# Pool engine: filler work in the source-row gather loop, with its scratch tile in SBUF

A Trainium2 kernel in raw Bass, reviewed for correctness before it was run.

## The reference

~~~python
import numpy as np
import jax
import jax.numpy as jnp
def _softmax(x, axis=-1):
    return jax.nn.softmax(x, axis=axis)
def _gelu(x):
    return jax.nn.gelu(x, approximate=True)
def _silu(x):
    return jax.nn.silu(x)
def _sigmoid(x):
    return jax.nn.sigmoid(x)
def _layernorm(x, axis=-1, eps=1e-05):
    m = jnp.mean(x, axis=axis, keepdims=True)
    v = jnp.var(x, axis=axis, keepdims=True)
    return (x - m) / jnp.sqrt(v + eps)
def _scatter_add(tgt, idx, src, axis=0):
    return tgt.at[idx].add(src)
def _segment_sum(src, seg, n):
    return jax.ops.segment_sum(src, seg, n)
kernel_name = 'mk_gnn_preln_d1_gnn_r8_afa90a'
def setup_inputs(seed: int=0):
    np.random.seed(seed)
    _w = jnp.asarray
    def _rec_inputs():
        import jax
        import jax.numpy as jnp
        _gk = jax.random.key(seed)
        x = -0.0005121 + 1.001 * jax.random.normal(jax.random.fold_in(_gk, 1), (6250, 64), jnp.float32)
        _s = jax.random.randint(jax.random.fold_in(_gk, 2), (100000,), 0, 6250, jnp.int32)
        _d = jax.random.randint(jax.random.fold_in(_gk, 3), (100000,), 0, 6250, jnp.int32)
        _loop = jnp.arange(6250, dtype=jnp.int32)
        src = jnp.concatenate([_s, _d, _loop])
        dst = jnp.concatenate([_d, _s, _loop])
        _o = jnp.argsort(dst, stable=True)
        src = src[_o]
        dst = dst[_o]
        edge_attr_32 = -9.77346e-05 + 0.999888 * jax.random.normal(jax.random.fold_in(_gk, 12), (206250, 32), jnp.float32)
        return (x, src, dst, edge_attr_32)
    x, src, dst, edge_attr_32 = _rec_inputs()
    def _L0_gnn_setup():
        import jax, jax.numpy as jnp
        import numpy as np
        N_NODES = 6250
        N_EDGES = 200000
        NODE_DIM = 64
        EDGE_DIM = 32
        UNITS = 64
        def _glorot(key, shape):
            fan_in, fan_out = (shape[0], shape[1])
            lim = jnp.sqrt(6.0 / (fan_in + fan_out))
            return jax.random.uniform(key, shape, jnp.float32, -lim, lim)
        key = jax.random.key(seed)
        ks = jax.random.split(key, 16)
        msg_in = 2 * NODE_DIM + EDGE_DIM
        upd_in = NODE_DIM + UNITS
        return {'node_features': jax.random.normal(ks[0], (N_NODES, NODE_DIM), jnp.float32), 'edge_features': jax.random.normal(ks[1], (N_EDGES, EDGE_DIM), jnp.float32), 'senders': jax.random.randint(ks[2], (N_EDGES,), 0, N_NODES, jnp.int32), 'receivers': jnp.sort(jax.random.randint(ks[3], (N_EDGES,), 0, N_NODES, jnp.int32)), 'W1': _glorot(ks[4], (msg_in, UNITS)), 'b1': jnp.zeros((UNITS,), jnp.float32), 'W2': _glorot(ks[5], (UNITS, UNITS)), 'b2': jnp.zeros((UNITS,), jnp.float32), 'Wa1': _glorot(ks[6], (msg_in, UNITS)), 'ba1': jnp.zeros((UNITS,), jnp.float32), 'Wa2': _glorot(ks[7], (UNITS, 1)), 'ba2': jnp.zeros((1,), jnp.float32), 'Wu1': _glorot(ks[8], (upd_in, UNITS)), 'bu1': jnp.zeros((UNITS,), jnp.float32), 'Wu2': _glorot(ks[9], (UNITS, UNITS)), 'bu2': jnp.zeros((UNITS,), jnp.float32)}
    _L0_gnn_all = _L0_gnn_setup()
    _L0_gnn_in = {k: v for k, v in _L0_gnn_all.items() if k in ('W1', 'b1', 'W2', 'b2', 'Wa1', 'ba1', 'Wa2', 'ba2', 'Wu1', 'bu1', 'Wu2', 'bu2')}
    del _L0_gnn_all
    return {'x': x, 'src': src, 'dst': dst, 'edge_attr_32': edge_attr_32, 'L0_gnn_W1': _L0_gnn_in['W1'], 'L0_gnn_b1': _L0_gnn_in['b1'], 'L0_gnn_W2': _L0_gnn_in['W2'], 'L0_gnn_b2': _L0_gnn_in['b2'], 'L0_gnn_Wa1': _L0_gnn_in['Wa1'], 'L0_gnn_ba1': _L0_gnn_in['ba1'], 'L0_gnn_Wa2': _L0_gnn_in['Wa2'], 'L0_gnn_ba2': _L0_gnn_in['ba2'], 'L0_gnn_Wu1': _L0_gnn_in['Wu1'], 'L0_gnn_bu1': _L0_gnn_in['bu1'], 'L0_gnn_Wu2': _L0_gnn_in['Wu2'], 'L0_gnn_bu2': _L0_gnn_in['bu2']}
def reference(x, src, dst, edge_attr_32, L0_gnn_W1, L0_gnn_b1, L0_gnn_W2, L0_gnn_b2, L0_gnn_Wa1, L0_gnn_ba1, L0_gnn_Wa2, L0_gnn_ba2, L0_gnn_Wu1, L0_gnn_bu1, L0_gnn_Wu2, L0_gnn_bu2):
    import jax
    import jax.numpy as jnp
    def _L0_gnn_ref(node_features, edge_features, senders, receivers, W1, b1, W2, b2, Wa1, ba1, Wa2, ba2, Wu1, bu1, Wu2, bu2):
        import jax, jax.numpy as jnp
        import numpy as np
        N_NODES = 6250
        N_EDGES = 200000
        NODE_DIM = 64
        EDGE_DIM = 32
        UNITS = 64
        def _glorot(key, shape):
            fan_in, fan_out = (shape[0], shape[1])
            lim = jnp.sqrt(6.0 / (fan_in + fan_out))
            return jax.random.uniform(key, shape, jnp.float32, -lim, lim)
        act = jax.nn.swish
        msg_in = jnp.concatenate([node_features[senders], node_features[receivers], edge_features], axis=-1)
        messages = act(msg_in @ W1 + b1) @ W2 + b2
        att_logits = act(msg_in @ Wa1 + ba1) @ Wa2 + ba2
        att = jax.nn.softmax(att_logits, axis=0)
        messages = messages * att
        aggregated = jax.ops.segment_sum(messages, receivers, num_segments=node_features.shape[0])
        upd_in = jnp.concatenate([node_features, aggregated], axis=-1)
        return act(upd_in @ Wu1 + bu1) @ Wu2 + bu2
    h = jnp.maximum(_layernorm(x, axis=-1), 0.0)
    x = x + _L0_gnn_ref(h, edge_attr_32, src, dst, L0_gnn_W1, L0_gnn_b1, L0_gnn_W2, L0_gnn_b2, L0_gnn_Wa1, L0_gnn_ba1, L0_gnn_Wa2, L0_gnn_ba2, L0_gnn_Wu1, L0_gnn_bu1, L0_gnn_Wu2, L0_gnn_bu2)
    return x
_drawn_inputs = setup_inputs
def setup_inputs(seed=0):
    import zlib
    import numpy as np
    out = dict(_drawn_inputs(seed))
    spreads = {'L0_gnn_b1': (0.0, 2.0),
     'L0_gnn_b2': (0.0, 2.0),
     'L0_gnn_ba1': (0.0, 0.8),
     'L0_gnn_bu1': (0.0, 0.1),
     'L0_gnn_bu2': (0.0, 0.1)}
    factors = {'edge_attr_32': 8.0,
     'L0_gnn_W1': 8.0,
     'L0_gnn_W2': 8.0,
     'L0_gnn_Wa1': 8.0,
     'L0_gnn_Wa2': 8.0}
    for name, (base, spread) in spreads.items():
        noise = np.random.default_rng([zlib.crc32(name.encode()), seed]).standard_normal(out[name].shape)
        drawn = base * np.exp(spread * noise) if base else spread * noise
        out[name] = jnp.asarray(drawn.astype(out[name].dtype))
    for name, factor in factors.items():
        out[name] = (out[name] * factor).astype(out[name].dtype)
    return out
~~~

## The kernel before

This version passed the check below.

Parts that the change does not touch are left out, as marked.

~~~python
import concourse.bass as bass
from concourse import mybir
from contextlib import ExitStack
N_EDGES = 206250
EDGE_TILES = 20
F32 = mybir.dt.float32
I32 = mybir.dt.int32
ALU = mybir.AluOpType
ACT = mybir.ActivationFunctionType
AX = mybir.AxisListType
def build(nc, x, src, dst, dst_row, efT, W1, b1, W2, b2, Wa1, ba1, Wa2, ba2, Wu1, bu1, Wu2, bu2, out):
    N, D = x.shape
    DE, C = efT.shape
    U = W2.shape[0]
    E = N_EDGES
    P = 128
    H2 = 2 * U
    U1 = U + 1
    TG = EDGE_TILES
    GE = TG * P
    NG = -(-C // GE)
    LAST = NG - 1
    TQ = 4
    NQ = TG // TQ
    TL = (C - LAST * GE) // P
    DUP = C - E
    WIN = P - DE
    NT = -(-N // P)
    NP = NT * P
    LT = N - (NT - 1) * P
    NBT = 4
    NB = NT // NBT
    NPAIR = (NT + 1) // 2
    UT = 8
    UB = NT // UT
    RING = 6
    ACT_ODD = 6
    assert NT == NB * NBT + 1 and NT == UB * UT + 1 and NG % 2 == 1 and NB == 12
    assert 0 <= DUP < P and TL % TQ == 0 and TL > 2 * TQ and src.shape == (P, C // P)
    assert H2 == P and 2 * D == P and U == D and DE * TQ == P
    PIECES = [(0, 4 * NBT), (4 * NBT, 8 * NBT), (8 * NBT, NT)]
    EPS = 1e-5
    LOW = -3.0e38
    p_tab = nc.dram_tensor("p_tab", (N, H2), F32).ap()
    q_tab = nc.dram_tensor("q_tab", (N, H2), F32).ap()
    ctx = ExitStack()
    with ctx:
        def sb(name, shape, dt=F32):
            return ctx.enter_context(nc.sbuf_tensor(name, shape, dt))
        def sem(name):
            return ctx.enter_context(nc.semaphore(name))
        def flat(t):
            return t[:].rearrange("p a b -> p (a b)")
        ident = sb("ident", [P, P])
        iota = sb("iota", [P, P])
        row_no = sb("row_no", [P, 1])
        ones = sb("ones", [P, P])
        tile0 = sb("tile0", [P, NT])
        mask = sb("mask", [P, TL])
        w_p = sb("w_p", [P, H2])
        w_q = sb("w_q", [P, H2])
        b_q = sb("b_q", [P, H2])
        wa2 = sb("wa2", [P, U])
        ba2c = sb("ba2c", [P, 1])
        w2e = sb("w2e", [U1, U])
        wu1d = sb("wu1d", [P, P])
        wu1a = sb("wu1a", [U, U])
        wu2d = sb("wu2d", [P, P])
        bu1c = sb("bu1c", [P, 1])
        bu2b = sb("bu2b", [P, D])
        x_sb = sb("x_sb", [P, NT, D])
        hP = sb("hP", [P, NPAIR * P])
        stat = sb("stat", [P, 6, NT])
        first_i = sb("first_i", [1, NG], I32)
        first_f = sb("first_f", [1, NG])
        base_f = sb("base_f", [1, NG])
        base_i = sb("base_i", [1, NG], I32)
        base = sb("base", [P, NG])
        row_of = sb("row_of", [P, NG])
        back = sb("back", [1, NG])
        bad = sb("bad", [P, 3])
        last_neg = sb("last_neg", [P, 1])
        wsum = sb("wsum", [P, 2])
        zp = sb("zp", [P, 1])
        w2T = sb("w2T", [U, U1])
        ww = sb("ww", [U1, U])
        wws = sb("wws", [U1, U])
        bad1 = sb("bad1", [1, 4])
        flag = sb("flag", [1, 1], I32)
        src_all = sb("src_all", [P, C // P], I32)
        src_i = sb("src_i", [P, TG], I32)
        dst_g = sb("dst_g", [P, TG], I32)
        dst_b = sb("dst_b", [WIN, TG * P], I32)
        rel = sb("rel", [P, C // P])
        rel_g = sb("rel_g", [P, 2, TG])
        q_win = sb("q_win", [P, 2, H2])
        p_rows = sb("p_rows", [P, 2, TG * H2])
        hot = sb("hot", [P, TG * WIN])
        comb = sb("comb", [P, 2, TG * P])
        s2 = sb("s2", [P, 2, TG, 2 * U1])
        prod = sb("prod", [P, 3 * TQ, U])
        lg = sb("lg", [P, TG])
        lgb = sb("lgb", [P, 4 * TG])
        qmax = sb("qmax", [32, 1])
        qmaxB = sb("qmaxB", [32, 32])
        top = sb("top", [32, 1])
        pmax = sb("pmax", [P, 1])
        gmax = sb("gmax", [1, 1])
        neg_max = sb("neg_max", [P, NG])
        fade = sb("fade", [P, 2])
        v = sb("v", [P, TG, U1])
        acc = sb("acc", [U1, NP])
        ref = sb("ref", [U1, NP])
        zall = sb("zall", [P, 1])
        rz = sb("rz", [P, 1])
        s2_all = s2[:].rearrange("p a t u -> p (a t u)")
        dst_i = s2_all[:, 0:C // P].bitcast(I32)
        rows = s2_all[:, C // P:C // P + RING * NBT * H2].rearrange("p (a t u) -> p a t u", a=RING, t=NBT)
        xc = flat(p_rows)[:, 0:2 * NPAIR * D].rearrange("p (t d) -> p t d", d=D)
        sq = flat(comb)[:, 0:NT * D].rearrange("p (t d) -> p t d", d=D)
        su = flat(p_rows)[:, 0:2 * UT * D].rearrange("p (a n) -> p a n", a=2)
        y = s2_all[:, 0:2 * UT * D].rearrange("p (a t d) -> p a t d", a=2, t=UT)
        hot_g = s2[:, 1].rearrange("p t u -> p (t u)")[:, 0:TG * P].rearrange("p (t n) -> p t n", t=TG)
        bank = [ctx.enter_context(nc.psum_tensor(f"bank{i}", [P, 512], F32)) for i in range(8)]
        ps_z = bank[0:NQ]
        ps_small = bank[5]
        ps_part = bank[6]
        ps_w = ps_small[:, 2 * P:2 * P + TG]
        iota_c = bank[7][:, 0:P]
        wa2c = bank[7][:, P:P + U]
        bu2c = bank[7][:, 2 * P:2 * P + D]
        ps_hT = bank[0:2]
        ps_p = [[bank[2], bank[3]], [bank[4], bank[6]]]
        ps_ww = bank[5]
        ps_u = [bank[3], bank[4], bank[0], bank[1], bank[2], bank[5], bank[3]]
        ps_zall = bank[7][:, 2 * P + D:2 * P + D + 1]
        ps_y = [bank[6], bank[7]]
        (zeroed, blank, ident_ok, const_ok, w_ld, w_ld2, first_ld, x_ok, low_ok, dve_step) = (
            sem(n) for n in ("zeroed", "blank", "ident_ok", "const_ok", "w_ld", "w_ld2", "first_ld", "x_ok", "low_ok", "dve_step"))
        xc_ok, sq_ok, std_ok, ww_done, ww_ok, scale_ok = (
            sem(n) for n in ("xc_ok", "sq_ok", "std_ok", "ww_done", "ww_ok", "scale_ok"))
        x_ld = [sem(f"x_ld{h}") for h in range(len(PIECES))]
        (base_ok, baseB_done, baseB_ok, var_ok, hn_ok, hT_done, h_ok, p_done, p_act, p_dve, q_done, q_ok) = (
            sem(n) for n in ("base_ok", "baseB_done", "baseB_ok", "var_ok", "hn_ok", "hT_done", "h_ok",
                             "p_done", "p_act", "p_dve", "q_done", "q_ok"))
        row_st = [sem(f"row_st{i}") for i in range(RING)]
        ef_ld = [sem("ef_ld0"), sem("ef_ld1")]
        src_ld = [sem("src_ld0"), sem("src_ld1")]
        dst_ld, dst_b_ld = sem("dst_ld"), sem("dst_b_ld")
        win_ld = [sem("win_ld0"), sem("win_ld1")]
        gath = [[sem(f"gath{a}{q}") for q in range(NQ)] for a in range(2)]
        (row_ok, rel_ok, hot_ok, abs_ok, comb_ok) = (sem(n) for n in ("row_ok", "rel_ok", "hot_ok", "abs_ok", "comb_ok"))
        tile_ok = sem("tile_ok")
        (z_done, z_ok, silu_ok, s_ok, lg_ok, qmax_ok, qmaxB_ok, top_ok, negm_ok) = (
            sem(n) for n in ("z_done", "z_ok", "silu_ok", "s_ok", "lg_ok", "qmax_ok", "qmaxB_ok", "top_ok", "negm_ok"))
        (w_ok, wm_ok, v_ok, part_done, acc_ok, ref_ok) = (
            sem(n) for n in ("w_ok", "wm_ok", "v_ok", "part_done", "acc_ok", "ref_ok"))
        (bad_ok, misfit_ok, flag_ok) = (sem(n) for n in ("bad_ok", "misfit_ok", "flag_ok"))
        (ws_ok, zp_ok, refx_ok, scaled_ok, zall_done, zall_ok, rz_ok) = (
            sem(n) for n in ("ws_ok", "zp_ok", "refx_ok", "scaled_ok", "zall_done", "zall_ok", "rz_ok"))
        (u_done, su_ok, y_done, y_ok) = (
            sem(n) for n in ("u_done", "su_ok", "y_done", "y_ok"))
        out_st = [sem("out_st0"), sem("out_st1")]
        (g_start, g_ld, g_gath, g_z, g_zok, g_th, g_pmax, g_maxT, g_gmax, g_maxB, g_negm, g_w, g_v, g_hot, g_part,
         g_acc, g_step) = (
            sem("g_" + n) for n in ("start", "ld", "gath", "z", "zok", "th", "pmax", "maxT", "gmax", "maxB", "negm",
                                    "w", "v", "hot", "part", "acc", "step"))
        turn = sem("turn")
        g_acc0, g_dve, g_silu, g_rel = sem("g_acc0"), sem("g_dve"), sem("g_silu"), sem("g_rel")
        g_zp, g_zall, g_zsum, g_rz, g_scale = (sem("g_" + n) for n in ("zp", "zall", "zsum", "rz", "scale"))
        def wait(eng, s, n):
            if not (isinstance(n, int) and n <= 0):
                eng.wait_ge(s, n)
        def groups(eng, body):
            for g in range(NG):
                body(g, g % 2)
        def tiles_of(b):
            return NBT if b < NB else 1
        def units(b):
            return UT if b < UB else 1
        def rows_of(b):
            return P if b < UB else U
        def by_act(b):
            return 2 * max(0, min(b + 1, ACT_ODD)) + max(0, b + 1 - ACT_ODD)
        def by_dve(b):
            return max(0, min(b + 1, NB) - ACT_ODD)
        def written_before(i):
            return 16 * (i // RING)
        def rows_stored(eng, fills):
            for k in range(RING):
                eng.wait_ge(row_st[k], 16 * len(range(k, fills, RING)))
        def is_last(g):
            return isinstance(g, int) and g == LAST
        def following(g):
            return tuple(g + k if not isinstance(g, int) or g + k <= LAST else None for k in (1, 2))
        def tiles(g):
            return TL if is_last(g) else TG
        def per(a, g, n):
            return (g - a) * (n // 2) + n
        def halves(t):
            return t.rearrange("p (t h u) -> p t h u", t=TQ, h=2)
        def silu_rows(a, q):
            return s2[:, a, q * TQ:(q + 1) * TQ, :].rearrange("p t (h u) -> p t h u", h=2)[:, :, :, 0:U]
        def load_window(eng, g, a):
            node = eng.value_load(base_i[0:1, bass.ds(g, 1)], min_val=0, max_val=N - WIN)
            eng.dma_start(q_win[0:WIN, a, :], q_tab[bass.ds(node, WIN), :]).then_inc(win_ld[a], 16)
        def load_ef(eng, g, a, s):
            T = tiles(g)
            eng.dma_start(comb[WIN:P, a, 0:T * P], efT[:, bass.ds(g * GE, T * P)]).then_inc(s, 16)
        def load_dst_b(eng, g):
            T = tiles(g)
            eng.dma_start(dst_b[:, 0:T * P], dst_row[:, bass.ds(g * GE, T * P)].broadcast_to([WIN, T * P])).then_inc(dst_b_ld, 16)
        x_t = x[0:(NT - 1) * P, :].rearrange("(t p) d -> p t d", p=P)
        p_t = p_tab[0:(NT - 1) * P, :].rearrange("(t p) d -> p t d", p=P)
        q_t = q_tab[0:(NT - 1) * P, :].rearrange("(t p) d -> p t d", p=P)
        out_t = out[0:(NT - 1) * P, :].rearrange("(t p) d -> p t d", p=P)
        WS = 16 * (2 * 2 + 4 + 2 + 3 + 1 + 4)
        block = ctx.enter_context(nc.Block())
        @block.sync
        def _(sp):
            for h in (0, 2):
                t0, t1 = PIECES[h][0], min(PIECES[h][1], NT - 1)
                sp.dma_start(x_sb[:, t0:t1, :], x_t[:, t0:t1, :]).then_inc(x_ld[h], 16)
            sp.wait_ge(zeroed, 1)
            sp.dma_start(x_sb[0:LT, NT - 1, :], x[(NT - 1) * P:N, :]).then_inc(x_ld[2], 16)
            with nc.allow_non_contiguous_dma(reason="one dst of each group"):
                sp.dma_start(first_i[:, 0:LAST], dst_row[:, 0:LAST * GE].rearrange("a (g e) -> a g e", e=GE)[:, :, 0]).then_inc(first_ld, 16)
            sp.dma_start(first_i[:, LAST:NG], dst_row[:, LAST * GE:LAST * GE + 1]).then_inc(first_ld, 16)
            sp.dma_start(src_all[:, 0:TG], src[:, 0:TG]).then_inc(src_ld[0], 16)
            sp.dma_start(src_all[:, TG:C // P], src[:, TG:C // P]).then_inc(src_ld[1], 16)
            sp.dma_start(dst_i, dst).then_inc(dst_ld, 16)
            load_dst_b(sp, 0)
            for a in range(2):
                sp.dma_start(q_win[WIN:P, a, 0:U], W1[2 * D:2 * D + DE, :]).then_inc(w_ld2, 16)
                sp.dma_start(q_win[WIN:P, a, U:H2], Wa1[2 * D:2 * D + DE, :]).then_inc(w_ld2, 16)
            sp.dma_start(wa2[:], Wa2.rearrange("a b -> b a").broadcast_to([P, U])).then_inc(w_ld2, 16)
            sp.dma_start(ba2c[:], ba2[None, :].broadcast_to([P, 1])).then_inc(w_ld2, 16)
            sp.dma_start(w2e[0:U, :], W2).then_inc(w_ld2, 16)
            sp.dma_start(w2e[U:U1, :], b2[None, :]).then_inc(w_ld2, 16)
            for j in range(2):
                half = slice(j * D, (j + 1) * D)
                sp.dma_start(bu1c[half, :], bu1[:, None]).then_inc(w_ld2, 16)
            sp.dma_start(b_q[:, 0:U], b1[None, :].broadcast_to([P, U])).then_inc(w_ld2, 16)
            sp.dma_start(b_q[:, U:H2], ba1[None, :].broadcast_to([P, U])).then_inc(w_ld2, 16)
            sp.dma_start(bu2b[:], bu2[None, :].broadcast_to([P, D])).then_inc(w_ld2, 16)
            sp.dma_start(wu1a[:], Wu1[D:D + U, :]).then_inc(w_ld2, 16)
            sp.wait_ge(blank, 3)
            for j in range(2):
                half = slice(j * D, (j + 1) * D)
                sp.dma_start(wu1d[half, half], Wu1[0:D, :]).then_inc(w_ld2, 16)
                sp.dma_start(wu2d[half, half], Wu2).then_inc(w_ld2, 16)
            def store_rows(tab, tab_t, b, i):
                if b < NB:
                    sp.dma_start(tab_t[:, b * NBT:(b + 1) * NBT, :], rows[:, i % RING, :, :]).then_inc(row_st[i % RING], 16)
                else:
                    sp.dma_start(tab[(NT - 1) * P:N, :], rows[0:LT, i % RING, 0, :]).then_inc(row_st[i % RING], 16)
            for b in range(NB + 1):
                sp.wait_ge(p_act, by_act(b))
                wait(sp, p_dve, by_dve(b))
                store_rows(p_tab, p_t, b, b)
            sp.wait_ge(var_ok, 3)
            load_ef(sp, 0, 0, ef_ld[0])
            load_ef(sp, 1, 1, ef_ld[1])
            for b in range(NB + 1):
                sp.wait_ge(q_ok, b + 1)
                store_rows(q_tab, q_t, b, NB + 1 + b)
            sp.wait_ge(base_ok, 1)
            rows_stored(sp, 2 * (NB + 1))
            load_window(sp, 0, 0)
            load_window(sp, 1, 1)
            sp.wait_ge(abs_ok, 2)
            load_dst_b(sp, 1)
            def load_group(g, a):
                nxt2 = following(g)[1]
                if nxt2 is not None:
                    sp.wait_ge(abs_ok, 2 * g + 4)
                    load_dst_b(sp, nxt2)
                    sp.wait_ge(z_done, (g + 1) * NQ)
                    load_ef(sp, nxt2, a, ef_ld[a])
                    load_window(sp, nxt2, a)
            groups(sp, load_group)
            for b in range(UB + 1):
                sp.wait_ge(y_ok, b + 1)
                if b < UB:
                    sp.dma_start(out_t[:, b * UT:(b + 1) * UT, :], y[:, b % 2, :, :]).then_inc(out_st[b % 2], 16)
                else:
                    sp.dma_start(out[(NT - 1) * P:N, :], y[0:LT, b % 2, 0, :]).then_inc(out_st[b % 2], 16)
            sp.wait_ge(out_st[0], 16 * (UB // 2 + 1))
            sp.wait_ge(out_st[1], 16 * (UB // 2))
        @block.gpsimd
        def _(pool):
            nc.gpsimd.memset(x_sb[:, NT - 1, :], 0.0).then_inc(zeroed, 1)
            nc.gpsimd.memset(acc[:], 0.0).then_inc(low_ok, 1)
            nc.gpsimd.memset(ones[:], 1.0).then_inc(const_ok, 1)
            nc.gpsimd.memset(ident[:], 0.0).then_inc(zeroed, 1)
            nc.gpsimd.memset(mask[:], 0.0).then_inc(zeroed, 1)
            nc.gpsimd.memset(xc[:, NT, :], 0.0).then_inc(blank, 1)
            nc.gpsimd.memset(wu1d[:], 0.0).then_inc(blank, 1)
            nc.gpsimd.memset(wu2d[:], 0.0).then_inc(blank, 1)
            nc.gpsimd.iota(iota[:], [[1, P]], base=0, channel_multiplier=0, allow_small_or_imprecise_dtypes=True).then_inc(const_ok, 1)
            nc.gpsimd.iota(row_no[:], [[0, 1]], base=0, channel_multiplier=-1, allow_small_or_imprecise_dtypes=True).then_inc(const_ok, 1)
            pool.wait_ge(zeroed, 3)
            nc.gpsimd.affine_select(out=ident[:], in_=ident[:], compare_op=ALU.not_equal, fill=1.0,
                                    base=0, pattern=[[-1, P]], channel_multiplier=1).then_inc(ident_ok, 1)
            nc.gpsimd.affine_select(out=mask[:], in_=mask[:], compare_op=ALU.is_gt, fill=1.0,
                                    base=DUP, pattern=[[-P, TL]], channel_multiplier=-1).then_inc(const_ok, 1)
            rows_stored(pool, NB + 1)
            def gather(g, a):
                if g < 2:
                    pool.wait_ge(src_ld[g], 16)
                for q in range(tiles(g) // TQ):
                    if g > 1:
                        if q == 3:
                            pool.wait_ge(tile_ok, g - 1)
                        else:
                            pool.wait_ge(z_ok, (g - 2) * NQ + q + 1)
                    for t in range(q * TQ, (q + 1) * TQ):
                        if g > 1 and t == 3 * TQ + 1:
                            pool.wait_ge(z_ok, (g - 2) * NQ + q + 1)
                        pool.indirect_dma_start(p_rows[:, a, t * H2:(t + 1) * H2], None, p_tab,
                                                bass.IndirectOffsetOnAxis(src_all[:, g * TG + t:g * TG + t + 1], 0)).then_inc(gath[a][q], 16)
            groups(pool, gather)
            pool.wait_ge(flag_ok, 1)
            misfit = pool.value_load(flag[0:1, 0:1], min_val=0, max_val=1)
            with pool.If(misfit == 1):
                nc.gpsimd.iota(tile0[:], [[P, NT]], base=0, channel_multiplier=0,
                               allow_small_or_imprecise_dtypes=True).then_inc(g_step, 1)
                def gather_all(g):
                    pool.wait_ge(g_start, g + 1)
                    pool.dma_start(dst_g[:, 0:tiles(g)], dst[:, bass.ds(g * TG, tiles(g))]).then_inc(g_ld, 16)
                    pool.dma_start(src_i[:, 0:tiles(g)], src[:, bass.ds(g * TG, tiles(g))]).then_inc(g_ld, 16)
                    load_ef(pool, g, 0, g_ld)
                    pool.wait_ge(g_ld, (g + 1) * 48)
                    pool.sem_inc(turn, 1)
                    for t in range(tiles(g)):
                        pool.indirect_dma_start(p_rows[:, 0, t * H2:(t + 1) * H2], None, p_tab,
                                                bass.IndirectOffsetOnAxis(src_i[:, t:t + 1], 0)).then_inc(g_gath, 16)
                        pool.indirect_dma_start(p_rows[:, 1, t * H2:(t + 1) * H2], None, q_tab,
                                                bass.IndirectOffsetOnAxis(dst_g[:, t:t + 1], 0)).then_inc(g_gath, 16)
                gather_all(0)
                with pool.Fori(1, LAST) as g:
                    gather_all(g)
                gather_all(LAST)
        @block.scalar
        def _(act):
            t0, t1 = PIECES[1]
            act.dma_start(x_sb[:, t0:t1, :], x_t[:, t0:t1, :]).then_inc(x_ld[1], 16)
            for j in range(2):
                half = slice(j * D, (j + 1) * D)
                act.dma_start(w_p[half, 0:U], W1[0:D, :]).then_inc(w_ld, 16)
                act.dma_start(w_p[half, U:H2], Wa1[0:D, :]).then_inc(w_ld, 16)
                act.dma_start(w_q[half, 0:U], W1[D:2 * D, :]).then_inc(w_ld, 16)
                act.dma_start(w_q[half, U:H2], Wa1[D:2 * D, :]).then_inc(w_ld, 16)
            act.wait_ge(const_ok, 1)
            nc.scalar.activation(rz[:], ones[:, 0:1], ACT.Sqrt)
            def square(h):
                ts = slice(*PIECES[h])
                act.wait_ge(xc_ok, h + 1)
                nc.scalar.activation(sq[:, ts, :], xc[:, ts, :], ACT.Square).then_inc(sq_ok, 1)
            def root(count, t0, t1):
                act.wait_ge(var_ok, count)
                nc.scalar.activation(stat[:, 3, t0:t1], stat[:, 0, t0:t1], ACT.Sqrt).then_inc(std_ok, 1)
            def node_rows(b):
                act.wait_ge(hT_done, b + 1)
                n = (tiles_of(b) + 1) // 2 * P
                nc.scalar.activation(hP[:, 2 * b * P:2 * b * P + n], ps_hT[b % 2][:, 0:n], ACT.Relu).then_inc(h_ok, 1)
            def take_p(b):
                act.wait_ge(p_done, b + 1)
                wait(act, row_st[b % RING], written_before(b))
                for j in range(min(2 if b < ACT_ODD else 1, tiles_of(b))):
                    n = (tiles_of(b) + 1) // 2
                    nc.scalar.activation(rows[:, b % RING, j:tiles_of(b):2, :], ps_p[b % 2][j][:, 0:n * H2].rearrange("p (k u) -> p k u", u=H2),
                                         ACT.Copy).then_inc(p_act, 1)
            square(0)
            square(1)
            root(2, 0, PIECES[1][1])
            node_rows(0)
            for b in range(NB + 1):
                if b < NB:
                    node_rows(b + 1)
                take_p(b)
                if b == 1:
                    square(2)
                if b == 3:
                    root(3, *PIECES[2])
            HALF = [(0, 2 * TQ * P), (2 * TQ * P, TG * P)]
            def one_hot_abs(g, a, k):
                c0, c1 = HALF[k][0], min(HALF[k][1], tiles(g) * P)
                if k == 0:
                    act.wait_ge(dst_b_ld, 16 * (g + 1))
                    wait(act, z_done, (g - 1) * NQ)
                nc.scalar.activation(comb[0:WIN, a, c0:c1], dst_b[:, c0:c1], ACT.Abs, bias=row_of[0:WIN, bass.ds(g, 1)]).then_inc(abs_ok, 1)
            def one_hot_relu(g, a, k):
                c0, c1 = HALF[k][0], min(HALF[k][1], tiles(g) * P)
                act.wait_ge(abs_ok, 2 * g + k + 1)
                nc.scalar.activation(comb[0:WIN, a, c0:c1], comb[0:WIN, a, c0:c1], ACT.Relu, scale=-1.0, bias=ones[0:WIN, 0:1]).then_inc(comb_ok, 1)
            act.wait_ge(row_ok, 1)
            for g in range(2):
                for k in range(2):
                    one_hot_abs(g, g, k)
                    one_hot_relu(g, g, k)
            nc.scalar.activation(ref[:], ones[0:U1, 0:1].broadcast_to([U1, NP]), ACT.Copy, scale=LOW).then_inc(low_ok, 1)
            def weights(g, a):
                act.wait_ge(negm_ok, 4 * (g + 1))
                nm = neg_max[:, bass.ds(g, 1)]
                act.sem_inc(turn, 1)
                nc.scalar.activation(ps_w[:, 0:tiles(g)], lgb[:, 0:tiles(g)], ACT.Exp, bias=nm).then_inc(w_ok, 1)
                if not (isinstance(g, int) and g == 0):
                    nc.scalar.activation(fade[:, a:a + 1], neg_max[:, bass.ds(g - 1, 1)], ACT.Exp, scale=-1.0, bias=nm).then_inc(w_ok, 1)
                else:
                    nc.scalar.activation(fade[:, a:a + 1], row_no[:], ACT.Exp).then_inc(w_ok, 1)
            def group(g, a):
                nxt2 = following(g)[1]
                if is_last(g):
                    weights(g - 1, 1 - a)
                for q in range(tiles(g) // TQ):
                    act.wait_ge(z_ok, g * NQ + q + 1)
                    nc.scalar.activation(silu_rows(a, q), halves(ps_z[q][:]), ACT.Silu).then_inc(silu_ok, 1)
                    if q == 2:
                        if g > 0 and not is_last(g):
                            weights(g - 1, 1 - a)
                        if nxt2 is not None:
                            one_hot_abs(nxt2, a, 0)
                    if q == 3 and nxt2 is not None:
                        one_hot_relu(nxt2, a, 0)
                    if q == 4 and nxt2 is not None:
                        one_hot_abs(nxt2, a, 1)
                        one_hot_relu(nxt2, a, 1)
            groups(act, group)
            nc.scalar.activation(rz[:], ones[:, 0:1], ACT.Exp)
            weights(LAST, 0)
            act.wait_ge(ref_ok, 2 * LAST + 1)
            act.wait_ge(low_ok, 3)
            for b in range(UB + 1):
                c = slice(b * UT * P, (b * UT + units(b)) * P)
                nc.scalar.activation(ref[:, c], ref[:, c], ACT.Exp, bias=last_neg[0:U1, :]).then_inc(refx_ok, 1)
            act.wait_ge(flag_ok, 1)
            misfit = act.value_load(flag[0:1, 0:1], min_val=0, max_val=1)
            with act.If(misfit == 1):
                def group_any(g):
                    for q in range(tiles(g) // TQ):
                        act.wait_ge(g_zok, g * NQ + q + 1)
                        nc.scalar.activation(silu_rows(0, q), halves(ps_z[q % 2][:]), ACT.Silu).then_inc(g_th, 1)
                    act.wait_ge(g_negm, g + 1)
                    nc.scalar.activation(ps_w[:, 0:tiles(g)], lgb[:, 0:tiles(g)], ACT.Exp, bias=neg_max[:, 1:2]).then_inc(g_w, 1)
                    nc.scalar.activation(fade[:, 0:1], neg_max[:, 0:1], ACT.Exp, scale=-1.0, bias=neg_max[:, 1:2]).then_inc(g_w, 1)
                group_any(0)
                with act.Fori(1, LAST) as g:
                    group_any(g)
                group_any(LAST)
            for b in range(UB + 1):
                n = (units(b) + 1) // 2 * P
                act.wait_ge(u_done, b + 1)
                wait(act, y_done, b - 1)
                nc.scalar.activation(su[0:rows_of(b), b % 2, 0:n], ps_u[b][0:rows_of(b), 0:n], ACT.Silu, bias=bu1c[0:rows_of(b), :]).then_inc(su_ok, 1)
        @block.tensor
        def _(pe):
            pe.wait_ge(ident_ok, 1)
            pe.wait_ge(w_ld, 128)
            def transpose_rows(b):
                pe.wait_ge(hn_ok, min(b // NBT, 2) + 1)
                wait(pe, h_ok, b - 1)
                for k in range((tiles_of(b) + 1) // 2):
                    pair = xc[:, 4 * b + 2 * k:4 * b + 2 * k + 2, :].rearrange("p t d -> p (t d)")
                    last = nc.tensor.transpose(ps_hT[b % 2][:, k * P:(k + 1) * P], pair, ident[:])
                last.then_inc(hT_done, 1)
            def table_rows(b, w, done):
                for t in range(tiles_of(b)):
                    k, half = t // 2, slice(t % 2 * D, (t % 2 + 1) * D)
                    last = nc.tensor.matmul(ps_p[b % 2][t % 2][:, k * H2:(k + 1) * H2], hP[half, (2 * b + k) * P:(2 * b + k + 1) * P], w[half, :],
                                            start=True, stop=True)
                last.then_inc(done, 1)
            transpose_rows(0)
            for b in range(NB + 1):
                if b < NB:
                    transpose_rows(b + 1)
                pe.wait_ge(h_ok, b + 1)
                wait(pe, p_act, by_act(b - 2))
                wait(pe, p_dve, by_dve(b - 2))
                table_rows(b, w_p, p_done)
                if b == 9:
                    pe.wait_ge(base_ok, 1)
                    nc.tensor.matmul(ps_small[:, 0:NG], ones[0:1, :], base_f[:], start=True, stop=True).then_inc(baseB_done, 1)
            for b in range(NB + 1):
                if b == 0:
                    pe.wait_ge(p_act, by_act(NB))
                    pe.wait_ge(p_dve, by_dve(NB))
                wait(pe, q_ok, b - 1)
                table_rows(b, w_q, q_done)
            pe.wait_ge(w_ld2, WS)
            pe.wait_ge(baseB_ok, 1)
            nc.tensor.transpose(ps_ww[0:U, 0:U1], w2e[:], ident[0:U1, 0:U1]).then_inc(ww_done, 1)
            pe.wait_ge(ww_ok, 1)
            nc.tensor.matmul(ps_ww[0:U1, 0:U], w2T[:], wu1a[:], start=True, stop=True).then_inc(ww_done, 1)
            pe.wait_ge(ww_ok, 2)
            pe.wait_ge(q_ok, NB + 1)
            def zmm(g, a, q):
                if q == 0:
                    pe.wait_ge(ef_ld[a], per(a, g, 16))
                    pe.wait_ge(win_ld[a], per(a, g, 16))
                wait(pe, silu_ok, (g - 1) * NQ + q + 1)
                if q in (0, 2):
                    pe.wait_ge(comb_ok, 2 * g + 1 + q // 2)
                for t in range(q * TQ, (q + 1) * TQ):
                    last = nc.tensor.matmul(ps_z[q][:, (t % TQ) * H2:(t % TQ + 1) * H2], comb[:, a, t * P:(t + 1) * P], q_win[:, a, :],
                                            start=True, stop=True)
                last.then_inc(z_done, 1)
            def sums(g):
                pe.wait_ge(v_ok, g + 1)
                pe.wait_ge(hot_ok, 2 * g + 2)
                wait(pe, acc_ok, g)
                T = tiles(g)
                if g == 1:
                    pe.wait_ge(bad_ok, 1)
                    nc.tensor.transpose(ps_part[0:1, P:2 * P], bad[:, 2:3], ident[:])
                for t in range(T):
                    last = nc.tensor.matmul(ps_part[0:U1, 0:WIN], v[:, t, :], hot[:, t * WIN:(t + 1) * WIN], start=(t == 0), stop=(t == T - 1))
                last.then_inc(part_done, 1)
            def group(g, a):
                nxt = following(g)[0]
                late = not (isinstance(g, int) and g == 0)
                quarters = range(tiles(nxt) // TQ) if nxt is not None else []
# ... lines 523 to 555 left out
            with pe.If(misfit == 1):
                def group_any(g):
                    pe.wait_ge(g_ld, (g + 1) * 48)
                    T = tiles(g)
# ... lines 560 to 613 left out
        def _(dve):
# ... lines 615 to 681 left out
            CG = LAST * TG
# ... lines 683 to 707 left out
            def one_hots(g, k):
                T = tiles(g)
# ... lines 710 to 746 left out
            def biased(g):
                T = tiles(g)
# ... lines 749 to 753 left out
            def lane_max(g):
                T = tiles(g)
# ... lines 756 to 771 left out
            def weighted(g, a):
                T = tiles(g)
# ... lines 774 to 801 left out
            def last_group(g, a):
                Q = TL // TQ
# ... lines 804 to 853 left out
            with dve.If(misfit == 1):
# ... lines 855 to 859 left out
                def group_any(g):
# ... lines 861 to 863 left out
                    T = tiles(g)
# ... lines 865 to 937 left out
_INS = ["x"] + ["L0_gnn_" + n for n in ("W1", "b1", "W2", "b2", "Wa1", "ba1", "Wa2", "ba2", "Wu1", "bu1", "Wu2", "bu2")]
def kernel(**inputs):
# ... lines 940 to 942 left out
    P = 128
    GE = EDGE_TILES * P
# ... lines 945 to 958 left out
    for name in ["x", "src", "dst", "dst_row", "efT"] + _INS[1:]:
        a = np.ascontiguousarray(laid[name])
        arrays[name] = a
        args.append(nc.dram_tensor(name, a.shape, mybir.dt.from_np(a.dtype), kind="ExternalInput").ap())
    args.append(nc.dram_tensor("out", inputs["x"].shape, F32, kind="ExternalOutput").ap())
# ... lines 964 to 967 left out
~~~

## The change

The gather loop on the Pool queue issues one indirect DMA per 128-edge tile, twenty to a group, back to back. This version spaces them out by placing a short Pool memset of a private 64-column scratch tile, `pause`, behind each issue. The scratch is never read. All semaphores, waits, gather destinations and arithmetic stay as they were, so only the pacing of the Pool engine against VectorE and the DMA rings should change.

~~~diff
--- before.py
+++ after.py
@@ -88,8 +88,9 @@
         bad1 = sb("bad1", [1, 4])
         flag = sb("flag", [1, 1], I32)
         src_all = sb("src_all", [P, C // P], I32)
         src_i = sb("src_i", [P, TG], I32)
+        pause = sb("pause", [P, D])
         dst_g = sb("dst_g", [P, TG], I32)
         dst_b = sb("dst_b", [WIN, TG * P], I32)
         rel = sb("rel", [P, C // P])
         rel_g = sb("rel_g", [P, 2, TG])
@@ -318,8 +319,9 @@
                         if g > 1 and t == 3 * TQ + 1:
                             pool.wait_ge(z_ok, (g - 2) * NQ + q + 1)
                         pool.indirect_dma_start(p_rows[:, a, t * H2:(t + 1) * H2], None, p_tab,
                                                 bass.IndirectOffsetOnAxis(src_all[:, g * TG + t:g * TG + t + 1], 0)).then_inc(gath[a][q], 16)
+                        nc.gpsimd.memset(pause[:], 0.0)
             groups(pool, gather)
             pool.wait_ge(flag_ok, 1)
             misfit = pool.value_load(flag[0:1, 0:1], min_val=0, max_val=1)
             with pool.If(misfit == 1):
~~~

## The check

The check is the build for the chip, then a run in the instruction-level simulator with its race detector on. The run must end, and the outputs must be finite and agree with the reference within bounds. The ways it can end:

A. it passes
B. a data race: two accesses to the same memory (SBUF, PSUM or DRAM) that nothing orders, a PSUM bank conflict among them
C. a semaphore race: a wait that different increments can meet, or an increment or clear that is not ordered with a wait and can change what the wait sees
D. deadlock or hang: instructions wait on each other for ever, whether the build finds the cycle, the simulator stops, or the run times out
E. NaN or inf turns up in an output or on the way
F. wrong values: finite, but they differ from the reference by more than the check allows
G. a read of memory that was never written or still holds another tile's data, or an access out of bounds
H. the build refuses the kernel: no space, an operand or instruction that the hardware rules do not allow, or a check of the builder such as low-precision accumulation
I. the chip stops the program with an error

## The review, before the run

The diff adds one allocation, `pause = sb("pause", [P, D])`, and one instruction, `nc.gpsimd.memset(pause[:], 0.0)`, inside the `t` loop of `gather`. The rest of the kernel passed as it stood, so the question is what these two lines can disturb.

**Write after write on `pause` (least trusted).** The memset carries no `then_inc`, and nothing waits for one memset before the next. C/P is 1612 (80 groups of 20 tiles plus 12), so 1612 memsets write the same 256 bytes on each of 128 partitions.
- Only Pool touches the tile, nothing reads it, and every write stores 0.0.
- Within a group quarter, only an indirect DMA issue stands between two memsets, apart from one `z_ok` wait at `t == 3 * TQ + 1`. A detector that wants every overlapping pair ordered by a semaphore, same engine included, would report the second memset.
- The Trainium skill's GPSIMD page describes the hazard as an instruction reading partitions that a different Q7 core wrote. Here core k rewrites its own partitions 16k to 16k+15 in program order and reads nothing.
- The old code only partly settles it. ScalarE writes `rz` twice without an increment, first with `ACT.Sqrt`, later with `ACT.Exp`. Long semaphore chains lie between those two, so they show that an instruction without an increment is accepted, but not that an immediate overwrite is.
- The wait `pool.wait_ge(zeroed, 3)` before `affine_select` covers a read after write, which is a different case.
- In-order writes from one engine leave one possible result, so this pair is probably accepted. It is the only real risk.

**Aliasing.** `pause` is its own `sbuf_tensor`. The views `xc`, `su`, `sq`, `y`, `rows`, `dst_i` and `hot_g` are cut from `p_rows`, `comb` and `s2`, and none can reach it. It lives in the same `ExitStack` as the rest, so its bytes are not reused. Safe.

**SBUF space.** The large tensors per partition are `acc` and `ref` at 25,088 bytes each, `s2` 20,800, `p_rows` and `comb` 20,480 each, `hP` 12,800, `x_sb` 12,544 and `dst_b` 10,240. Everything together comes to about 188 KB, or 184 KiB, and `pause` adds 256 bytes. About 208 KiB is usable. Safe, and the 256-byte shift keeps later tensors aligned.

**Semaphore counts.** Each quarter still adds 4 × 16 to `gath[a][q]`, from the DMA alone. The memset raises nothing, so no threshold in any consumer moves. No clear or new increment appears. Safe.

**Order of the gathers.** The waits on `src_ld`, `tile_ok` and `z_ok` still stand before the DMAs they guard, including the split at `t == 3 * TQ + 1`. The memset follows the DMA issue and cannot let a later DMA pass its wait. Each gather's data is still published by its own DMA increment, not by the memset. Safe.

**Deadlock.** The memset waits for nothing and no one waits for it. Pool only arrives later at its next wait and at `flag_ok`. Contention with VectorE for the shared SBUF port lasts one instruction at a time and delays only. Safe.

**Timing uncovering an old fault.** Slower gathers delay `gath`, and everything downstream is semaphore-ordered. Prefetches on the sync queue are gated by `abs_ok` and `z_done`, not by elapsed time. The `p_rows` halves are overwritten only after the `z_ok` or `tile_ok` wait for group g−2. Slowing Pool widens these gaps.

**Legality.** This is an fp32 memset of [128, 64] in SBUF on GpSimd, the same form as the existing `memset(wu1d[:], 0.0)`. No PSUM operand, dtype change or register is involved.

**Uninitialised reads and numerics.** `pause` is never read, and no arithmetic operand changes. Outputs should match the earlier version. The fallback branch under `misfit` is untouched.

Every suspicion but the first is closed by the code. The first depends on how strictly overlapping writes from one in-order engine are judged.

A 0.67, B 0.26, C 0.01, D 0.02, E 0.005, F 0.01, G 0.01, H 0.01, I 0.005.

Forecast: A.

## The result

The version failed with a data race.

~~~text
RaceCondition: Single-core race (core 0)
WRITE(pause) without proper synchronization with prior op WRITE(pause) which is Pool instruction #19, but this WRITE is only synchronized with Pool instructions through #16.
Prior Instruction I-1647 :  PL Memset out=[dt.float32@pause_set:[[64, 128], [1, 64]]] mode=Const constant=0 
Current Instruction I-1651 :  PL Memset out=[dt.float32@pause_set:[[64, 128], [1, 64]]] mode=Const constant=0 
~~~

## The repair

A later version passed the same check. Against the failing version:

~~~diff
--- before.py
+++ after.py
@@ -83,19 +83,18 @@
         wsum = sb("wsum", [P, 2])
         zp = sb("zp", [P, 1])
         w2T = sb("w2T", [U, U1])
         ww = sb("ww", [U1, U])
         wws = sb("wws", [U1, U])
         bad1 = sb("bad1", [1, 4])
         flag = sb("flag", [1, 1], I32)
         src_all = sb("src_all", [P, C // P], I32)
         src_i = sb("src_i", [P, TG], I32)
-        pause = sb("pause", [P, D])
         dst_g = sb("dst_g", [P, TG], I32)
         dst_b = sb("dst_b", [WIN, TG * P], I32)
         rel = sb("rel", [P, C // P])
         rel_g = sb("rel_g", [P, 2, TG])
         q_win = sb("q_win", [P, 2, H2])
         p_rows = sb("p_rows", [P, 2, TG * H2])
         hot = sb("hot", [P, TG * WIN])
         comb = sb("comb", [P, 2, TG * P])
         s2 = sb("s2", [P, 2, TG, 2 * U1])
@@ -314,19 +313,19 @@
                         if q == 3:
                             pool.wait_ge(tile_ok, g - 1)
                         else:
                             pool.wait_ge(z_ok, (g - 2) * NQ + q + 1)
                     for t in range(q * TQ, (q + 1) * TQ):
                         if g > 1 and t == 3 * TQ + 1:
                             pool.wait_ge(z_ok, (g - 2) * NQ + q + 1)
                         pool.indirect_dma_start(p_rows[:, a, t * H2:(t + 1) * H2], None, p_tab,
                                                 bass.IndirectOffsetOnAxis(src_all[:, g * TG + t:g * TG + t + 1], 0)).then_inc(gath[a][q], 16)
-                        nc.gpsimd.memset(pause[:], 0.0)
+                        pool.nop(cycle_cnt=180)
             groups(pool, gather)
             pool.wait_ge(flag_ok, 1)
             misfit = pool.value_load(flag[0:1, 0:1], min_val=0, max_val=1)
             with pool.If(misfit == 1):
                 nc.gpsimd.iota(tile0[:], [[P, NT]], base=0, channel_multiplier=0,
                                allow_small_or_imprecise_dtypes=True).then_inc(g_step, 1)
                 def gather_all(g):
                     pool.wait_ge(g_start, g + 1)
                     pool.dma_start(dst_g[:, 0:tiles(g)], dst[:, bass.ds(g * TG, tiles(g))]).then_inc(g_ld, 16)
~~~

## Which parts matter

Each of these was run through the same check:

- only the part of the repair at lines 323 to 323 (from `nc.gpsimd.memset(pause[:], 0.0)`) of the failing version: passed the check

## Why

The failing line is `nc.gpsimd.memset(pause[:], 0.0)`, placed after each indirect DMA of the gather loop. Each trip of `for t in range(q * TQ, (q + 1) * TQ)` writes the whole tile: the tool prints `pause_set:[[64, 128], [1, 64]]`, which is 128 partitions of 64 fp32 elements. The next trip writes the same bytes again.

The only thing between two such memsets inside one quarter is `pool.indirect_dma_start(...)`, apart from one `z_ok` wait at `t == 3 * TQ + 1`. For groups 0 and 1 even that wait is absent, because it needs `g > 1`. Neither the memset nor any later Pool compute instruction in this loop has a `then_inc`, so no wait in the loop can be aimed at its completion. The DMA does carry an increment, `.then_inc(gath[a][q], 16)`, but that reports the gathered data, and Pool does not wait on it in this loop.

The message says exactly this. The earlier `WRITE(pause)` is Pool instruction #19, and the current `WRITE(pause)` "is only synchronized with Pool instructions through #16". What Pool can know of its own finished work through semaphores stops three instructions short of the earlier memset. Both instructions are on the same engine, `PL Memset`, both write the constant 0, and the checker still reports the pair. Program order on the Pool queue did not count as an ordering for this pair, and equal values did not excuse the overlap.

The repair replaces the memset with `pool.nop(cycle_cnt=180)`. A nop has no memory operand, so no write of `pause` is left to be ordered. This replacement alone, at line 323, passed the check, so it is the whole cure. Removing `pause = sb("pause", [P, D])` only tidies up: with the memset gone, the tile is unused, and the run that left the allocation in place passed.

The repair does cure the fault, since the overlapping writes no longer exist. It also keeps a delay after each issue. By the Trainium skill's Advanced Engine Details page, a NOP's count is in sequencer cycles, at 1.2 GHz for Pool, so 180 cycles is about 150 ns at the default profile.

Another repair would be to give the memset its own semaphore increment and have Pool wait on it before the next memset. That was not run.

The evidence leaves three things open. It does not show how the checker numbers Pool instructions, so which earlier event covers "through #16" cannot be counted out. It does not show which trip I-1647 and I-1651 belong to, nor whether the memset or the nop gives the better pacing.

## On a chip

Harm on a chip is unlikely, and the objection looks like the checker's alone. The Trainium skill's GPSIMD page says each Q7 core serves the same 16 partitions of every instruction and goes to the next one after finishing its share, so each core would rewrite only its own bytes; by the code every write is 0.0 and nothing reads `pause`. No chip run is shown.

## The review in hindsight

The review named the cause and chose another letter. It put this pair first as "the only real risk", noted that the memset has no `then_inc`, and wrote that a strict detector "would report the second memset", with B at 0.26.

The step that went wrong is "In-order writes from one engine leave one possible result, so this pair is probably accepted." That argues that the outcome is harmless, while the check asks whether anything it counts as synchronization orders the accesses.

The printed code leaned the other way without settling it. The review set aside `pool.wait_ge(zeroed, 3)` as "a read after write, which is a different case". But `affine_select(out=ident[:], in_=ident[:], ...)` also overwrites what an earlier Pool memset wrote, so that wait covers a write after write as well. ScalarE likewise waits on its own `abs_ok` before rewriting `comb` in `one_hot_relu`. Both waits also cover a read, so neither shows that a bare overwrite needs one. The `rz` pair the review itself found to be separated by long semaphore chains. The accumulating matmuls into `ps_part[0:U1, 0:WIN]` in `sums` do write the same bytes again with no wait between them, but on TensorE; no shown Pool compute instruction overwrote bytes at once without a wait.

## What to carry to other kernels

When filler or scratch work is added to a loop, treat its output tile as a shared buffer: the race detector here reported two writes by one engine of the same constant to a tile that nobody reads. When a Pool instruction writes the same bytes on every trip, check that between trips the engine passes a wait that covers the earlier write, or an explicit drain; a DMA increment in between that the engine never waited on did not serve here. If only a delay is wanted, an instruction with no memory operand, such as the nop that passed here, avoids the question.
